# A change to a kernel

A Trainium2 kernel in raw Bass. Each change is traced through the code before it is run; then its result is given, and at the end why.

## The inputs

From the reference program:

~~~python
kernel_name = 'mk_gps_d1_gnn_r8_09e7db'
~~~

The reference program's inputs, by name, type and shape:

~~~text
x: float32 [6250, 512]
src: int32 [100000]
dst: int32 [100000]
L0_gnn_W_src: float32 [512, 512]
L0_gnn_b_src: float32 [512]
L0_gnn_W_dst: float32 [512, 512]
L0_gnn_b_dst: float32 [512]
L0_gnn_W_val: float32 [512, 512]
L0_gnn_b_val: float32 [512]
L0_gnn_attn_l: float32 [8, 64]
L0_gnn_attn_r: float32 [8, 64]
L0_mix_Wq: float32 [512, 512]
L0_mix_Wk: float32 [512, 512]
L0_mix_Wv: float32 [512, 512]
L0_mix_Wo: float32 [512, 512]
L0_mix_omega_q: float32 [64, 64]
L0_mix_omega_k: float32 [64, 64]
L0_ffn_gate_w: float32 [1, 512, 8]
L0_ffn_experts: float32 [8, 512, 512]
~~~

## The kernel

This version passes the check below. Parts that the changes do not touch are left out, as marked.

~~~python
import concourse.bass as bass
from concourse import mybir
from contextlib import ExitStack
FP32 = mybir.dt.float32
INT32 = mybir.dt.int32
BF16 = mybir.dt.bfloat16
ALU = mybir.AluOpType
ACT = mybir.ActivationFunctionType
AX = mybir.AxisListType
N, D = 6250, 512
E = 100000
H, F = 8, 64
P = 125
T = N // P
ET = E // P
KC = D // 128
GT = 2 * P
G = N // GT
C = H // 2
NCH = 16
CL = E // NCH
CT = CL // P
X = 8
CAP = N // X
SLOT = 112
XT = 7
# ... lines 27 to 35 stand in the diff
NB = -(-CT // TB)
EPS_LN = 1e-5
EPS_PHI = 1e-8
FCLAMP = 50.0
FAR = -1.0e30
BITS = 30
SINK = 8
SCALE = F ** -0.5
class Steps:
    def __init__(self, eng, sem, passed=None):
        self.passed = passed
        self.eng, self.sem, self.base, self.n, self.i, self.per = eng, sem, 0, 0, 0, 0
    def loop(self, i, per):
        if self.per == 0:
            self.base += self.n
        self.n, self.i, self.per = 0, i, per
    def end(self, trips):
        assert self.n == self.per, (self.n, self.per)
        self.base, self.n, self.i, self.per = self.base + trips * self.per, 0, 0, 0
    def done(self, ins, apart=False):
        self.n += 1
        ins.then_inc(self.sem, 1)
        self.eng.wait_ge(self.sem, self.i * self.per + self.base + self.n)
        if apart:
            self.eng.sem_inc(self.passed, 1)
def trips(eng, n, trip):
    trip(0)
    with eng.Fori(1, n) as i:
        trip(i)
def staggered(eng, stages, steps=None, per=0):
# ... lines 66 to 73 left out
    with eng.Fori(LAG, T) as c:
        if steps:
            steps.loop(c, per)
        for n, f in stages:
            f(c - n)
    if steps:
        steps.end(T)
# ... lines 81 to 84 left out
def gps_layer(nc, x, srcT, dstT, dst, W_src, b_src, W_dst, b_dst, W_val, b_val, attn_l, attn_r,
              Wq, Wk, Wv, Wo, omega_q, omega_k, gate_w, experts, out):
    ctx = ExitStack()
    with ctx:
        def sb(name, shape, dt=FP32):
            return ctx.enter_context(nc.sbuf_tensor(name, shape, dt))
        def sem(name):
            return ctx.enter_context(nc.semaphore(name))
        def dram(name, shape):
            return nc.dram_tensor(name, shape, FP32, kind="Internal").ap()
        el_tab = dram("el_tab", (N, H))
        er_tab = dram("er_tab", (N, H))
        val_tab = dram("val_tab", (N, D))
        xm_tab = dram("xm_tab", (N, D))
        x1_tab = dram("x1_tab", (N, D))
        er_starts = dram("er_starts", (E, H))
        start_tab = dram("start_tab", (P, T))
        ends_tab = dram("ends_tab", (128, 4))
        xs_tab = dram("xs_tab", (ROWS, D))
        y_tab = dram("y_tab", (ROWS + 1, D))
        R1 = sb("R1", [128, 26024])
        R2 = sb("R2", [128, 16384])
        xnT_all = R1[:, 0:KC * N].rearrange("p (k n) -> p k n", k=KC)
# ... lines 108 to 112 left out
        accd = R1[0:P, T * D:T * D + T * H].rearrange("p (t h) -> p t h", t=T)
        EW = R2[0:P, 0:ET * H].rearrange("p (t h) -> p t h", h=H)
# ... lines 115 to 117 left out
        ring = R2[0:P, 6400:6400 + RING * D].rearrange("p (s n) -> p s n", s=RING)
        ELP = R2[0:P, 0:ET * H].rearrange("p (g c h) -> p g c h", c=NCH, h=H)
        ert = R2[0:P, 8448:8448 + ET * H].rearrange("p (g c h) -> p g c h", c=NCH, h=H)
        scan_x = R2[:, 8448:8448 + CL]
        tops = R2[0:P, 14592:14592 + ET].bitcast(INT32)
        cthr = R2[0:P, 15400:15415]
        look = R2[0:P, 0:ET * H]
        exp_w = R2[:, 0:X * KC * D].rearrange("p (e k n) -> p e k n", e=X, k=KC)
        s_wsrc = R1[:, 0:2048].rearrange("p (k n) -> p k n", k=KC)
        s_wdst = R1[:, 2048:4096].rearrange("p (k n) -> p k n", k=KC)
        s_prod = R1[:, 4096:6144].rearrange("p (k n) -> p k n", k=KC)
        s_al = R1[:, 6144:6656]
        s_ar = R1[:, 6656:7168]
        s_bs = R1[:, 7168:7680]
        s_bd = R1[:, 7680:8192]
# ... lines 133 to 140 stand in the diff
        before = sb("before", [128, 128])
        omk = sb("omk", [128, 128])
        omq = sb("omq", [128, 128])
        half2 = sb("half2", [128, 2])
        bval = R2[0:P, 15616:16128]
        welr = R2[:, 16128:16192].rearrange("p (k n) -> p k n", k=KC)
        belr = R2[0:P, 16192:16208]
        gw = sb("gw", [128, KC, X])
        eps = sb("eps", [128, 1])
        kvb = R1[:, 25000:25512].rearrange("p (c n) -> p c n", c=C)
        kob = R1[:, 25512:26024].rearrange("p (c n) -> p c n", c=C)
# ... lines 152 to 158 stand in the diff
        xn = [wk(2048 + 1024 * b, 1024).rearrange("p (j n) -> p j n", j=2) for b in range(2)]
        elr_sb = [wk(a_, 32).rearrange("p (j n) -> p j n", j=2) for a_ in (4096, 6200)]
        st6 = wk(4128, 12).rearrange("p (j n) -> p j n", j=2)
        mv = wk(4140, 4).rearrange("p (j n) -> p j n", j=2)
        std = wk(4144, 2)
        rstd = wk(4146, 2)
        xT1 = [wk(4200 + 1000 * b, 1000) for b in range(2)]
        xT13 = [a_.rearrange("p (k n) -> p k n", k=KC) for a_ in xT1]
        xT = [wk(1000 * b, 1000).rearrange("p (k n) -> p k n", k=KC) for b in range(2)]
# ... lines 168 to 179 left out
        cand = wk(0, 64).rearrange("p (k c) -> p k c", k=NCH)
# ... lines 181 to 189 left out
        cmp = wk(3272, ET // 2)
# ... lines 191 to 195 left out
        den = wk(4150, H)
        xT6 = wk(4200, 500)
        xT63 = xT6.rearrange("p (k n) -> p k n", k=KC)
        gK, gA, gB, sel, win, pre, cnt_t, keep = [work[0:P, a_:a_ + T * X]
                                                  for a_ in (5100, 2600, 2200, 3000, 3400, 4000, 4400, 5500)]
        slot_s = sb("slot_s", [P, T], INT32)
        slot_g = sb("slot_g", [P, T], INT32)
        rcnt = sb("rcnt", [P, T])
        noff = sb("noff", [P, T])
        tb = [sb(f"tb{i}", [P, T]) for i in range(3)]
        sm = sb("sm", [P, 8, X])
        smi = sb("smi", [P, 4, X], INT32)
        xs = [work[0:SLOT, D * s:D * (s + 1)] for s in range(2)]
        xsT = [work[:, 1024 + 448 * s:1472 + 448 * s] for s in range(2)]
        ys = [work[0:SLOT, 2048 + D * s:2560 + D * s] for s in range(2)]
        yg = [R2[0:P, D * s:D * (s + 1)] for s in range(NF)]
        x1_all = acc
        ps = ctx.enter_context(nc.psum_tensor("ps", [128, 8, 512], FP32))
        def two(b, rows=128):
            return ps[0:rows, b:b + 2, 0:500]
        def chunk(b, k, lo, n, rows=128):
            return ps[0:rows, b + k // 2, (k % 2) * GT + lo:(k % 2) * GT + lo + n]
        names = """elr_params omega_params xn_ready xnT_ready elr_ready idx_loaded val_params proj_params consts_ready
# ... lines 219 to 226 stand in the diff
            gate_read gate_psum xn2_ready xn2_transposed col_ready col_psum cnt_ready cnt_psum pre_ready
            pre_psum xsT_copied y_psum act_step var_ready std_ready kexp_done qexp_done el_t_copied dst_read
            er_t_copied shifted dve_step dve_passed dve_misc""".split()
        S = {n: sem(n) for n in names}
        x_loaded = [sem(f"x_loaded{b}") for b in range(2)]
        elr_written = [sem(f"elr_written{b}") for b in range(2)]
        xT_kept = [sem(f"xT_kept{b}") for b in range(2)]
        xT_loaded = [sem(f"xT_loaded{b}") for b in range(2)]
# ... lines 235 to 242 stand in the diff
        def rows(tab, t):
            return tab[bass.ds(t * P, P), :]
        block = ctx.enter_context(nc.Block())
        @block.sync
        def _(sp_):
            eng = sp_
            wv4 = "(k p) n -> p k n"
            eng.dma_start(s_wsrc, W_src.rearrange(wv4, p=128)).then_inc(S["elr_params"], 16)
            eng.dma_start(s_wdst, W_dst.rearrange(wv4, p=128)).then_inc(S["elr_params"], 16)
# ... lines 252 to 256 left out
            def load_x(g, b, used):
                if used is not None:
                    eng.wait_ge(S["xn_ready"], used)
                for j in range(2):
                    eng.dma_start(x_in[b][0:P, j, :], rows(x, 2 * g + j)).then_inc(x_loaded[b], 16)
# ... lines 262 to 264 left out
            el_v = el_tab.rearrange("(t p) h -> p t h", p=P)
            er_v = er_tab.rearrange("(t p) h -> p t h", p=P)
            def store_logits(g, b):
                eng.wait_ge(S["elr_ready"], g + 1)
                eng.dma_start(el_v[:, bass.ds(2 * g, 2), :], elr_sb[b][0:P, :, 0:H]).then_inc(elr_written[b], 16)
                eng.dma_start(er_v[:, bass.ds(2 * g, 2), :], elr_sb[b][0:P, :, H:2 * H]).then_inc(elr_written[b], 16)
            load_x(0, 0, None)
            def trip(i):
                load_x(2 * i + 1, 1, 4 * i)
                keep_xT(2 * i, 0)
                if not isinstance(i, int):
                    store_logits(2 * i - 2, 0)
                load_x(2 * i + 2, 0, 4 * i + 2)
                keep_xT(2 * i + 1, 1)
                if not isinstance(i, int):
                    store_logits(2 * i - 1, 1)
            trip(0)
            eng.dma_start(src_i[:, :], srcT).then_inc(S["idx_loaded"], 16)
# ... lines 283 to 291 left out
            with nc.allow_non_contiguous_dma(reason="32-byte rows"):
                with eng.Fori(1, G // 2) as i:
# ... lines 294 to 300 left out
                eng.dma_start(look[:, 0:T * H].rearrange("p (t h) -> p t h", h=H), er_v).then_inc(S["er_back"], 16)
                eng.dma_start(smi[0:NCH, 0, 0:1], dst.rearrange("(c r) -> c r", c=NCH)[:, 0:1]).then_inc(S["er_back"], 16)
# ... lines 303 to 305 left out
            for b in range(2):
                eng.wait_ge(elr_written[b], 32 * (G // 2 + 1 - b))
            def load_xT(g, b, used):
                if used is not None:
                    eng.wait_ge(S["v_psum"], used)
                eng.dma_start(xT[b], xnT_all[:, :, bass.ds(g * GT, GT)]).then_inc(xT_loaded[b], 16)
            def store_val(g, b):
                for j in range(2):
# ... lines 314 to 326 stand in the diff
                eng.wait_ge(val_written[j], 16 * G)
            eng.wait_ge(S["er_started"], 16 * (T + 1))
            eng.dma_start(R2[0:P, 8448:8448 + ET * H], er_starts.rearrange("(p r) h -> p (r h)", p=P)).then_inc(S["ert_loaded"], 16)
            def trip(g):
                for j in range(2):
                    eng.wait_ge(xm_out[j], 16 * g)
                    eng.dma_start(xm[0:P, j, :], rows(x, 2 * g + j)).then_inc(xm_in[j], 16)
                for j in range(2):
                    eng.wait_ge(S["xm_ready"], 2 * g + j + 1)
                    eng.dma_start(rows(xm_tab, 2 * g + j), xm[0:P, j, :]).then_inc(xm_out[j], 16)
            trips(eng, G, trip)
# ... lines 338 to 341 left out
            for c in range(NCH):
                eng.dma_start(scan_m[H * c:H * c + H, :].bitcast(INT32), dst[c * CL:(c + 1) * CL].partition_broadcast(H)).then_inc(S["dst_loaded"], 16)
# ... lines 344 to 346 left out
            with nc.allow_non_contiguous_dma(reason="ends of chunks"):
                for c in range(NCH):
                    eng.dma_start(cand[H * c:H * c + H, :, :], ends_tab.rearrange("(k h) c -> h k c", h=H)).then_inc(S["ends_written"], 16)
            eng.wait_ge(S["segmax_ready"], 1)
            def hold(sem_, value):
                eng.wait_ge(sem_, value)
                eng.sem_inc(S["sp_passed"], 1)
            def load_xm(t):
                hold(S["xm_back"], 16 * t)
                eng.dma_start(xmb[0:P, bass.ds(t % 4, 1), :].rearrange("p a n -> p (a n)"), rows(xm_tab, t)).then_inc(S["xm_back"], 16)
            def store_x1(t):
                hold(S["x1_ready"], t + 1)
                hold(S["x1_kept"], 16 * t)
                eng.dma_start(rows(x1_tab, t), xmb[0:P, bass.ds(t % 4, 1), :].rearrange("p a n -> p (a n)")).then_inc(S["x1_kept"], 16)
# ... lines 361 to 364 left out
            with eng.Fori(4, T) as t:
# ... lines 366 to 375 left out
            def load_xs(n, s):
                eng.dma_start(xs[s], xs_tab[bass.ds(n * SLOT, SLOT), :]).then_inc(xs_loaded[s], 16)
            def store_y(n, s):
                eng.wait_ge(S["y_ready"], n + 1)
                eng.dma_start(y_tab[bass.ds(n * SLOT, SLOT), :], ys[s]).then_inc(y_out[s], 16)
# ... lines 381 to 383 left out
            def trip(i, back=True):
                for s in range(2):
                    n = 2 * i + s
                    eng.wait_ge(S["xs_transposed"], n + 1)
                    load_xs(n + 2, s)
                    if back:
                        eng.dma_start(x1_all[:, bass.ds(n, 1), :].rearrange("p a n -> p (a n)"), rows(x1_tab, n)).then_inc(S["x1_back"], 16)
                    store_y(n, s)
            trips(eng, T // 2, trip)
            with eng.Fori(T // 2, NT // 2 - 1) as i:
# ... lines 394 to 396 left out
            def trip(t):
                eng.wait_ge(S["out_ready"], t + 1)
                eng.dma_start(rows(out, t), x1_all[:, bass.ds(t, 1), :].rearrange("p a n -> p (a n)")).then_inc(S["out_done"], 16)
            trips(eng, T, trip)
            eng.wait_ge(S["out_done"], 16 * T)
        @block.gpsimd
        def _(eng):
            st = Steps(eng, S["pool_step"], S["pool_passed"])
            for t_ in (omk, omq):
                st.done(eng.memset(t_[:, :], 0.0))
            eng.sem_inc(S["consts_ready"], 1)
            for t_ in (ident, halves, half2, before):
                st.done(eng.memset(t_[:, :], 0.0))
            for t_ in (kvb, kob, kvacc):
# ... lines 411 to 420 left out
            eng.sem_inc(S["consts_ready"], 1)
            node, start, nxt = noff[:, :], tb[0][:, :], tb[1][:, :]
            eng.dma_start(tops, dstT[0, :].partition_broadcast(P)).then_inc(S["tops_loaded"], 16)
            st.done(eng.memset(look, 0.0))
            eng.dma_start(er_starts.rearrange("(p r) h -> p (r h)", p=P), look).then_inc(S["tops_loaded"], 16)
            st.done(eng.iota(node, pattern=[[P, T]], base=0, channel_multiplier=1, allow_small_or_imprecise_dtypes=True))
            st.done(eng.memset(nxt, float(E)))
            st.done(eng.iota(cthr, pattern=[[CL, NCH - 1]], base=CL, channel_multiplier=0, allow_small_or_imprecise_dtypes=True))
            eng.sem_inc(S["node_ready"], 1)
            for n, tab_ in enumerate((dstT[0:1, :].rearrange("o (a b) -> (o a) b", b=MIDS), dst.rearrange("(a b) -> a b", b=P))):
                w_ = tab_.shape[1]
                eng.wait_ge(S["row_ready"], n + 1)
                for t in range(T):
                    eng.indirect_dma_start(out=look[:, w_ * t:w_ * t + w_].bitcast(INT32), out_offset=None, in_=tab_,
                                           in_offset=bass.IndirectOffsetOnAxis(ap=slot_g[:, t:t + 1], axis=0)).then_inc(S["looked_up"], 16)
# ... lines 436 to 442 left out
            eng.indirect_dma_start(out=sm[0:NCH, 0, :], out_offset=None, in_=er_tab[:, :],
                                   in_offset=bass.IndirectOffsetOnAxis(ap=smi[0:NCH, 0, 0:1], axis=0)).then_inc(S["chunk_er"], 16)
            for t in range(T):
                eng.indirect_dma_start(out=er_starts[:, :], out_offset=bass.IndirectOffsetOnAxis(ap=slot_s[:, t:t + 1], axis=0),
                                       in_=look[:, t * H:t * H + H], in_offset=None,
                                       bounds_check=E - 1, oob_is_err=False).then_inc(S["er_started"], 16)
            eng.wait_ge(S["chunk_er"], 16)
            eng.wait_ge(S["er_started"], 16 * T)
            eng.dma_start(er_starts[0:NCH, :], sm[0:NCH, 0, :]).then_inc(S["er_started"], 16)
# ... lines 452 to 485 stand in the diff
            st.done(eng.memset(one125[:, :], float(P)))
            st.done(eng.memset(zrow[:, :], 0.0))
            st.done(eng.iota(thr[:, :], pattern=[[0, 1]], base=P, channel_multiplier=P, allow_small_or_imprecise_dtypes=True))
            st.done(eng.iota(sm[:, 4, :], pattern=[[XR, X]], base=0, channel_multiplier=0, allow_small_or_imprecise_dtypes=True))
# ... lines 490 to 528 stand in the diff
                eng.indirect_dma_start(out=xs_tab[:, :], out_offset=bass.IndirectOffsetOnAxis(ap=slot_s[:, t:t + 1], axis=0),
                                       in_=acc[:, t, :], in_offset=None,
                                       bounds_check=ROWS - 1, oob_is_err=False).then_inc(S["scattered"], 16)
            NT = X * XT
            for s in range(2):
                eng.wait_ge(y_out[s], 16 * (NT // 2))
            for t in range(T):
                if t >= NF:
                    eng.wait_ge(S["out_ready"], t - NF + 1)
                eng.indirect_dma_start(out=yg[t % NF], out_offset=None, in_=y_tab[:, :],
                                       in_offset=bass.IndirectOffsetOnAxis(ap=slot_g[:, t:t + 1], axis=0))\
                    .then_inc(yg_loaded[t % NF // 2], 16)
        @block.tensor
        def _(pe):
            pe.sem_inc(S["tile_free"], RING)
            pe.sem_inc(S["onehot_free"], 2)
            pe.sem_inc(S["acc_free"], 2)
# ... lines 546 to 548 left out
            pe.wait_ge(S["welr_ready"], 1)
# ... lines 550 to 567 left out
            def trip(i):
                turn(2 * i, 0, 2 * i - 1)
                logits(2 * i - 1, 1)
                turn(2 * i + 1, 1, 2 * i)
                logits(2 * i, 0)
            with pe.Fori(1, G // 2) as i:
# ... lines 574 to 630 left out
            def trip(i):
                group(2 * i, 0, i)
                group(2 * i + 1, 1, i)
            trips(pe, G // 2, trip)
# ... lines 635 to 638 left out
            def attention(g):
# ... lines 640 to 642 left out
                for c in range(C):
                    last = mm(chunk(2, c, 0, GT), kob[:, c, :], xnT_all[:, c, bass.ds(g * GT, GT)])
# ... lines 645 to 647 left out
                pe.wait_ge(S["xm_ready"], 2 * g)
                for j in range(2):
                    for c in range(C):
                        last = mm(ps[0:P, 4 + j, :], attnT3[:, c, j * P:j * P + P], w_o[:, c, :], c == 0, c == C - 1)
                    last.then_inc(S["wo_psum"], 1)
            attention(0)
            attention(1)
            output(0)
            with pe.Fori(2, G) as g:
# ... lines 657 to 663 stand in the diff
                    if k >= 2:
                        pe.wait_ge(S[copied], k - 1)
                    for g in range(TB * k, min(TB * k + TB, CT)):
                        last = pe.transpose(ps[:, b0 + k % 2, (g % TB) * P:(g % TB) * P + P], tab_[:, g, :, :].rearrange("p c h -> p (c h)"),
                                            ident[0:P, 0:P])
                    last.then_inc(S["seg_t_psum"], 1)
            pe.wait_ge(S["negdst_ready"], 1)
            pe.wait_ge(S["iota_ready"], 1)
            mm(ps[0:T, 4, 0:ET // 2], ones[0:1, 0:T], negdst[0:1, :].rearrange("p (u s) -> p u s", s=2)[:, :, 0]).then_inc(S["f_psum"], 1)
            pe.wait_ge(S["cmp_ready"], 1)
            mm(ps[0:1, 5, 0:T], cnt[0:T, 1:2], ident[0:T, 0:T]).then_inc(S["hi_psum"], 1)
            for k in range(NB):
                pe.wait_ge(S["weights_ready"], k + 1)
                if k >= 2:
                    pe.wait_ge(S["weights_kept"], k - 1)
                for g in range(TB * k, min(TB * k + TB, CT)):
# ... lines 680 to 682 left out
            pe.wait_ge(S["weights_kept"], NB)
            zb16 = zrow.bitcast(BF16)
            def block_sums(c):
                lo = pe.value_load(hi_tab[0:1, bass.ds(c, 1)], min_val=0, max_val=ET // 2 - 1)
                hi = pe.value_load(hi_tab[0:1, bass.ds(c + 1, 1)], min_val=0, max_val=ET // 2 - 1)
                a = c % 2
                pe.wait_ge(S["acc_free"], c + 1)
                o512 = ps[0:P, bass.ds(2 * a, 1), :].rearrange("p a n -> p (a n)")
                o8 = ps[0:P, bass.ds(2 * a + 1, 1), 0:H].rearrange("p a n -> p (a n)")
                mm(o512, zb16[0:1, 0:P], zb16[0:1, 0:D], True, False)
                mm(o8, zb16[0:1, 0:P], zb16[0:1, 0:H], True, False)
                def tiles(u, lastone):
                    for s in range(2):
# ... lines 696 to 698 left out
                        m = mm(o512, onehot[s][0:P, :], ring[:, bass.ds((2 * u + s) % RING, 1), :].rearrange("p a n -> p (a n)"), False, stop)
                        if not lastone:
                            m.then_inc(S["tile_free"], 1)
                        mm(o8, onehot[s][0:P, :], EW[:, bass.ds(2 * u + s, 1), :].rearrange("p a n -> p (a n)"), False, stop)\
                            .then_inc(S["onehot_free"], 1)
                with pe.If(lo < hi):
                    with pe.Fori(lo, hi) as u:
# ... lines 706 to 720 left out
            def trip(i):
                pe.wait_ge(S["col_ready"], i + 1)
                mm(ps[0:P, 0, 0:X], ones[0:P, 0:P], sm[:, 0, :]).then_inc(S["col_psum"], 1)
            trips(pe, SINK, trip)
            def trip(i):
                pe.wait_ge(S["cnt_ready"], i + 1)
                mm(ps[0:P, 1, 0:X], ones[0:P, 0:P], sm[:, 1, :]).then_inc(S["cnt_psum"], 1)
            trips(pe, BITS + 1, trip)
# ... lines 729 to 733 left out
            def turn_xs(n, s):
                pe.wait_ge(xs_loaded[s], 16 * (n // 2 + 1))
                pe.wait_ge(S["xsT_copied"], max(n - 1, 0) if isinstance(n, int) else n - 1)
# ... lines 737 to 739 left out
            def product(n, s, e_):
                pe.wait_ge(S["xsT_copied"], n + 1)
                pe.wait_ge(S["y_ready"], max(n - 1, 0) if isinstance(n, int) else n - 1)
# ... lines 743 to 746 left out
            def trip(i, final=False):
                for m in range(2 * XT):
                    if not (final and m == 2 * XT - 1):
                        turn_xs(i * 2 * XT + m + 1, (m + 1) % 2)
                    product(i * 2 * XT + m, m % 2, 2 * i + m // XT)
            turn_xs(0, 0)
            trip(0)
            with pe.Fori(1, X // 2 - 1) as i:
# ... lines 755 to 757 left out
        def _(act):
# ... lines 759 to 776 left out
            with act.Fori(1, G // 2) as i:
# ... lines 778 to 809 left out
            def trip(g):
                group(g)
            trips(act, G, trip)
            for k in range(NB):
                act.wait_ge(S["seg_t_psum"], k + 1)
                n = min(TB, CT - TB * k) * P
                fn(scan_e[:, TB * k * P:TB * k * P + n], ps[:, k % 2, 0:n], ACT.Copy).then_inc(S["el_t_copied"], 1)
            act.wait_ge(S["dst_read"], 1)
            m3 = scan_m.rearrange("q (p g) -> q g p", g=CT)
            for k in range(NB):
                act.wait_ge(S["seg_t_psum"], NB + k + 1)
                n = min(TB, CT - TB * k)
                fn(m3[:, TB * k:TB * k + n, :], ps[:, 2 + k % 2, 0:n * P].rearrange("q (g p) -> q g p", g=n), ACT.Copy).then_inc(S["er_t_copied"], 1)
            for k in range(NB):
# ... lines 824 to 826 left out
            act.wait_ge(S["iota_ready"], 1)
            act.wait_ge(S["hi_ready"], 1)
            def onehots(u, c):
                for s in range(2):
# ... lines 831 to 833 left out
                    act.wait_ge(S["onehot_free"], k2 + 1)
# ... lines 835 to 839 left out
            def block_onehots(c):
                lo = act.value_load(hi_tab[0:1, bass.ds(c, 1)], min_val=0, max_val=ET // 2 - 1)
                hi = act.value_load(hi_tab[0:1, bass.ds(c + 1, 1)], min_val=0, max_val=ET // 2 - 1)
                with act.If(lo < hi):
                    with act.Fori(lo, hi) as u:
                        onehots(u + 1, c)
                if not isinstance(c, int) or c >= 4:
# ... lines 847 to 849 left out
                if not isinstance(c, int) or c < T - 1:
                    onehots(hi, c + 1)
                return hi
            def copy_sums(c, hi):
                act.wait_ge(S["onehot_free"], 2 * (hi + c) + 2 + 2)
# ... lines 855 to 857 left out
                fn(accd[:, bass.ds(c, 1), :].rearrange("p a n -> p (a n)"), ps[0:P, bass.ds(2 * a + 1, 1), 0:H].rearrange("p a n -> p (a n)"), ACT.Copy)\
                    .then_inc(S["acc_free"], 1)
# ... lines 860 to 864 left out
            def last_xn2(c):
                if isinstance(c, int) and c >= T - 4:
                    copy_xn2(c)
            staggered(act, ((0, lambda c: copy_sums(c, block_onehots(c))), (2, deviation2), (4, last_xn2)))
            def trip(i):
                for s in range(2):
                    n = 2 * i + s
                    act.wait_ge(S["xs_transposed"], n + 1)
                    act.wait_ge(S["y_psum"], max(n - 1, 0) if isinstance(n, int) else n - 1)
                    fn(xsT[s], ps[:, 4 + s, 0:KC * SLOT], ACT.Copy).then_inc(S["xsT_copied"], 1)
            trips(act, X * XT // 2, trip)
        @block.vector
        def _(v):
            st = Steps(v, S["dve_step"], S["dve_passed"])
            v.wait_ge(S["elr_params"], 96)
            for w_, a_, o_ in ((s_wsrc, s_al, 0), (s_wdst, s_ar, H)):
                st.done(v.tensor_tensor(out=s_prod, in0=w_, in1=a_.unsqueeze(1).to_broadcast([128, KC, D]), op=ALU.mult))
                st.done(v.tensor_reduce(out=welr[:, :, o_:o_ + H], in_=s_prod.rearrange("p k (h f) -> p k h f", h=H), axis=AX.X, op=ALU.add))
            for b_, a_, o_ in ((s_bs, s_al, 0), (s_bd, s_ar, H)):
                st.done(v.tensor_tensor(out=b_, in0=b_, in1=a_, op=ALU.mult))
                st.done(v.tensor_reduce(out=belr[:, o_:o_ + H], in_=b_[0:P, :].rearrange("p (h f) -> p h f", h=H), axis=AX.X, op=ALU.add))
            v.sem_inc(S["welr_ready"], 1)
            def norm(g, b, u):
                v.wait_ge(x_loaded[b], 32 * (u + 1))
                for j in range(2):
                    st.done(v.bn_stats(out=st6[0:P, j, :], in_=x_in[b][0:P, j, :]), apart=True)
# ... lines 891 to 896 left out
            def add_bias(g, b, u):
                v.wait_ge(S["elr_psum"], g + 1)
                v.wait_ge(elr_written[b], 32 * u)
                v.tensor_tensor(out=elr_sb[b][0:P, :, :], in0=ps[0:P, 4, 0:32].rearrange("p (j n) -> p j n", j=2),
                                in1=belr[:, :].unsqueeze(1).to_broadcast([P, 2, 2 * H]), op=ALU.add).then_inc(S["elr_ready"], 1)
            def trip(i):
                st.loop(i, 8)
                for b in range(2):
                    v.wait_ge(S["xn_transposed"], 4 * i)
                    norm(2 * i + b, b, i)
                    if not isinstance(i, int) or i > 0:
                        add_bias(2 * i + b - 2, b, i - 1)
            node, start, nxt, tmp = noff[:, :], tb[0][:, :], tb[1][:, :], tb[2][:, :]
            def below(row, n, out_):
                l3 = look[:, 0:T * n].rearrange("p (t n) -> p t n", n=n)
                st.done(v.tensor_tensor(out=l3, in0=row, in1=node.unsqueeze(2).to_broadcast([P, T, n]), op=ALU.is_lt))
                st.done(v.tensor_reduce(out=out_, in_=l3, axis=AX.X, op=ALU.add))
            def look_at(n):
                return look[:, 0:T * n].bitcast(INT32).rearrange("p (t n) -> p t n", n=n)
            def first_top():
                v.wait_ge(S["node_ready"], 1)
                v.wait_ge(S["tops_loaded"], 32)
# ... lines 919 to 922 left out
                v.sem_inc(S["row_ready"], 1)
            def first_tile():
                v.wait_ge(S["looked_up"], 16 * T)
# ... lines 926 to 929 left out
                v.sem_inc(S["row_ready"], 1)
            def first_edge():
                v.wait_ge(S["looked_up"], 32 * T)
                below(look_at(P), P, tmp)
                st.done(v.scalar_tensor_tensor(out=start, in0=start, scalar=float(P), in1=tmp, op0=ALU.mult, op1=ALU.add))
                v.sem_inc(S["row_ready"], 1)
            def first_row():
                c3 = look[:, 0:T * (NCH - 1)].rearrange("p (t n) -> p t n", n=NCH - 1)
                st.done(v.tensor_tensor(out=c3, in0=start.unsqueeze(2).to_broadcast([P, T, NCH - 1]),
                                        in1=cthr.unsqueeze(1).to_broadcast([P, T, NCH - 1]), op=ALU.is_ge))
                st.done(v.tensor_reduce(out=tmp, in_=c3, axis=AX.X, op=ALU.add))
                v.wait_ge(S["starts_moved"], 48)
                st.done(v.tensor_tensor(out=nxt, in0=start, in1=nxt, op=ALU.is_lt))
                st.done(v.tensor_scalar(start, start, float(NCH), float(-E), ALU.mult, ALU.add))
                st.done(v.scalar_tensor_tensor(out=start, in0=tmp, scalar=float(1 - NCH * CL), in1=start, op0=ALU.mult, op1=ALU.add))
                st.done(v.tensor_tensor(out=start, in0=start, in1=nxt, op=ALU.mult))
                st.done(v.tensor_scalar(slot_s[:, :], start, float(E), None, ALU.add))
                v.sem_inc(S["row_ready"], 1)
            trip(0)
            st.end(1)
# ... lines 950 to 952 left out
            st.end(2)
            for step_, lo_, hi_ in ((first_tile, 2, 6), (first_edge, 6, 11), (first_row, 11, G // 2)):
                st.n -= 8 * lo_
                with v.Fori(lo_, hi_) as i:
                    trip(i)
                st.end(hi_)
# ... lines 959 to 971 left out
            def trip(g):
                st.loop(g, 3)
                def values(j):
                    v.wait_ge(S["vg_psum"], 2 * g + j + 1)
                    v.wait_ge(val_written[j], 16 * g)
                    v.tensor_tensor(out=vout[:, j, :], in0=ps[0:P, 2, :], in1=bval[:, :], op=ALU.add).then_inc(S["vg_read"], 1)
                values(0)
                for j in range(2):
                    v.wait_ge(S["fk_psum"], 2 * g + j + 1)
                    v.wait_ge(S["kv_psum"], g)
                    v.tensor_scalar(phi[0:P, j, :], ps[0:P, 4, :], FCLAMP, None, ALU.min).then_inc(S["fk_read"], 1)
                    v.tensor_scalar(nk[0:P, j, :], ps[0:P, 7, 0:H], EPS_PHI * EPS_PHI, None, ALU.max).then_inc(S["fk_read"], 1)
                for j in range(2):
                    v.wait_ge(S["kexp_done"], 4 * g + 2 * j + 2)
                    st.done(v.tensor_scalar(nk[0:P, j, :], nk[0:P, j, :], EPS_PHI, None, ALU.max))
                    p3 = phi[0:P, j, :].rearrange("p (h m) -> p h m", h=H)
                    v.tensor_tensor(out=p3, in0=p3, in1=nk[0:P, j, :].unsqueeze(2).to_broadcast([P, H, F]), op=ALU.mult)\
                        .then_inc(S["phi_ready"], 1)
                values(1)
                v.wait_ge(S["kv_psum"], g + 1)
                v.wait_ge(S["kv_added"], g)
                v.tensor_tensor(out=kvacc[:, :, :], in0=kvacc[:, :, :], in1=ps[:, 5:7, 0:258], op=ALU.add).then_inc(S["kv_added"], 1)
                v.wait_ge(S["fq_psum"], g + 1)
                v.tensor_scalar(ts, two(0), FCLAMP, None, ALU.min).then_inc(S["fq_read"], 1)
                v.wait_ge(S["lq_psum"], g + 1)
                v.tensor_scalar(ts2, two(2), EPS_PHI * EPS_PHI, None, ALU.max).then_inc(S["lq_read"], 1)
                v.wait_ge(S["qexp_done"], 2 * g + 2)
                st.done(v.tensor_scalar(ts2, ts2, EPS_PHI, None, ALU.max))
                v.tensor_tensor(out=xnT_all[:, :, bass.ds(g * GT, GT)], in0=ts3, in1=ts23, op=ALU.mult).then_inc(S["phiq_ready"], 1)
# ... lines 1001 to 1006 stand in the diff
                for c in range(C):
                    v.tensor_copy(kob[h_, c, h_], kv4[h_, c, 128:129].to_broadcast([F, F])).then_inc(S["dve_misc"], 1)
                v.tensor_copy(kvb[h_, :, h_], kv4[h_, :, h_]).then_inc(S["kvb_ready"], 4)
            v.wait_ge(S["dve_misc"], 2 * C)
            def divide(g):
                v.wait_ge(S["qkv_psum"], g + 1)
                st.done(v.reciprocal(rq.rearrange("p (b n) -> p b n", b=2), two(2)))
                v.wait_ge(S["wo_psum"], 2 * g)
# ... lines 1015 to 1023 left out
            with v.Fori(1, G) as g:
                st.loop(g, 1)
                divide(g)
                add_x(g - 1)
            st.end(G)
# ... lines 1029 to 1031 left out
            v.sem_inc(S["negdst_ready"], 1)
            v.wait_ge(S["dst_loaded"], 16 * NCH)
            st.done(v.tensor_copy(scan_d, scan_m.bitcast(INT32)))
            v.sem_inc(S["dst_read"], 1)
            st.done(v.tensor_tensor(out=scan_p[:, 1:CL], in0=scan_d[:, 1:CL], in1=scan_d[:, 0:CL - 1], op=ALU.is_equal))
            st.done(v.memset(scan_p[:, 0:1], 0.0))
            v.wait_ge(S["er_t_copied"], NB)
            st.done(v.tensor_tensor_scan(out=scan_x, data0=scan_p[:, 0:CL], data1=scan_m, initial=0.0, op0=ALU.mult, op1=ALU.add))
            v.wait_ge(S["el_t_copied"], NB)
# ... lines 1041 to 1048 left out
            v.sem_inc(S["ends_ready"], 1)
            v.wait_ge(S["f_psum"], 1)
            v.wait_ge(S["iota_ready"], 1)
            st.done(v.tensor_scalar(cmp[0:T, :], ps[0:T, 4, 0:ET // 2], thr[0:T, :], 0.0, ALU.add, ALU.is_gt))
            st.done(v.tensor_reduce(out=cnt[0:T, 0:1], in_=cmp[0:T, :], axis=AX.X, op=ALU.add))
            st.done(v.tensor_scalar(cnt[0:T, 1:2], cnt[0:T, 0:1], -1.0, 0.0, ALU.add, ALU.max))
            v.sem_inc(S["cmp_ready"], 1)
# ... lines 1056 to 1058 left out
            v.sem_inc(S["hi_ready"], 1)
            v.wait_ge(S["ends_written"], 16 * (NCH + 1))
            cd = cand.rearrange("p k (a b) -> p (k a) b", b=2)
            for side, edge in ((0, scan_d[:, 0:1]), (1, scan_d[:, CL - 1:CL])):
                st.done(v.tensor_scalar(candv, cd[:, :, 0], edge, FAR, ALU.not_equal, ALU.mult))
                st.done(v.tensor_tensor(out=candv, in0=candv, in1=cd[:, :, 1], op=ALU.add))
                st.done(v.tensor_reduce(out=cfl[:, side:side + 1], in_=candv, axis=AX.X, op=ALU.max))
                st.done(v.tensor_scalar(scan_m, scan_d, edge, FAR, ALU.not_equal, ALU.mult))
                st.done(v.scalar_tensor_tensor(out=scan_e, in0=scan_m, scalar=cfl[:, side:side + 1], in1=scan_e, op0=ALU.add, op1=ALU.max))
            v.sem_inc(S["segmax_ready"], 1)
            for k in range(NB):
# ... lines 1070 to 1072 left out
            ew_v = EW.rearrange("p (c g) h -> p g c h", c=NCH)
            for k in range(NB):
                v.wait_ge(S["weights_psum"], k + 1)
                n = min(TB, CT - TB * k)
                v.tensor_copy(ew_v[:, TB * k:TB * k + n, :, :], ps[0:P, 6 + k % 2, 0:n * 128].rearrange("p (g c h) -> p g c h", g=n, c=NCH))\
                    .then_inc(S["weights_kept"], 1)
            v.wait_ge(S["weights_kept"], NB)
            def messages(u):
                for s in range(2):
                    v.wait_ge(S["vals_ready"], 2 * u + s + 1)
                    r3 = ring[:, bass.ds((2 * u + s) % RING, 1), :].rearrange("p a (h f) -> p (a h) f", h=H)
                    w_ = EW[:, bass.ds(2 * u + s, 1), :].rearrange("p a h -> p (a h)").unsqueeze(2).to_broadcast([P, H, F])
                    v.tensor_tensor(out=r3, in0=r3, in1=w_, op=ALU.mult).then_inc(S["msg_ready"], 1)
            def block_messages(c):
                lo = v.value_load(hi_tab[0:1, bass.ds(c, 1)], min_val=0, max_val=ET // 2 - 1)
                hi = v.value_load(hi_tab[0:1, bass.ds(c + 1, 1)], min_val=0, max_val=ET // 2 - 1)
                with v.If(lo < hi):
                    with v.Fori(lo, hi) as u:
# ... lines 1091 to 1105 left out
            def make_x1(t):
                v.wait_ge(S["acc_free"], t + 3)
# ... lines 1108 to 1111 left out
                a3 = a1.rearrange("p (h f) -> p h f", h=H)
                st.done(v.tensor_tensor(out=a3, in0=a3, in1=den[0:P, :].unsqueeze(2).to_broadcast([P, H, F]), op=ALU.mult))
# ... lines 1114 to 1116 left out
                v.sem_inc(S["dve_passed"], 1)
                st.done(v.bn_stats(out=st6[0:P, 0, :], in_=slot_of(t)), apart=True)
# ... lines 1119 to 1133 left out
            def trip(i):
                st.loop(i, 6)
                st.done(v.tensor_tensor(out=te(gB), in0=te(gK), in1=over_e(sa[:, :]), op=ALU.mult))
                st.done(v.tensor_reduce(out=sm[:, 0, :], in_=et(gB), axis=AX.X, op=ALU.add))
                v.sem_inc(S["col_ready"], 1)
                v.wait_ge(S["col_psum"], i + 1)
                st.done(v.reciprocal(sm[:, 2, :], ps[0:P, 0, 0:X]))
                st.done(v.tensor_tensor(out=te(gB), in0=te(gK), in1=over_t(sm[:, 2, :]), op=ALU.mult))
                st.done(v.tensor_reduce(out=sr[:, :], in_=te(gB), axis=AX.X, op=ALU.add))
                st.done(v.reciprocal(sa[:, :], sr[:, :]))
            trips(v, SINK, trip)
            st.end(SINK)
# ... lines 1146 to 1149 left out
            def trip(i):
                st.loop(i, 6)
                st.done(v.tensor_tensor(out=trial, in0=cur, in1=bit, op=ALU.bitwise_or))
                st.done(v.tensor_tensor(out=te(sel), in0=te(gA), in1=over_t(trial.bitcast(FP32)), op=ALU.is_ge))
                st.done(v.tensor_reduce(out=sm[:, 1, :], in_=et(sel), axis=AX.X, op=ALU.add))
                v.sem_inc(S["cnt_ready"], 1)
                v.wait_ge(S["cnt_psum"], i + 1)
                st.done(v.scalar_tensor_tensor(out=hit, in0=ps[0:P, 1, 0:X], scalar=float(CAP), in1=bit, op0=ALU.is_ge, op1=ALU.mult))
                st.done(v.tensor_tensor(out=cur, in0=cur, in1=hit, op=ALU.bitwise_or))
                st.done(v.tensor_scalar(bit, bit, 0.5, None, ALU.mult))
            trips(v, BITS, trip)
            st.end(BITS)
# ... lines 1162 to 1164 left out
            st.done(v.tensor_reduce(out=sm[:, 1, :], in_=et(sel), axis=AX.X, op=ALU.add))
            v.sem_inc(S["cnt_ready"], 1)
# ... lines 1167 to 1171 left out
            def rank(r):
                v.sem_inc(S["pre_ready"], 1)
# ... lines 1174 to 1183 left out
            st.done(v.tensor_reduce(out=rcnt[:, :], in_=te(sel), axis=AX.X, op=ALU.add))
# ... lines 1185 to 1187 left out
            st.done(v.tensor_reduce(out=sr[:, :], in_=te(win), axis=AX.X, op=ALU.add))
# ... lines 1189 to 1195 left out
            st.done(v.tensor_reduce(out=sr[:, :], in_=te(pre), axis=AX.X, op=ALU.add))
            st.done(v.tensor_tensor(out=noff[:, :], in0=noff[:, :], in1=lose[:, :], op=ALU.mult))
            st.done(v.tensor_tensor(out=slot_s[:, :], in0=noff[:, :], in1=sr[:, :], op=ALU.add))
            st.done(v.scalar_tensor_tensor(out=slot_g[:, :], in0=lose[:, :], scalar=float(ROWS), in1=sr[:, :], op0=ALU.mult, op1=ALU.add))
            v.sem_inc(S["slots_ready"], 1)
            def trip(i):
                for s in range(2):
                    n = 2 * i + s
                    v.wait_ge(S["y_psum"], n + 1)
                    v.wait_ge(y_out[s], 16 * i)
                    v.tensor_copy(ys[s], ps[0:SLOT, 6 + s, :]).then_inc(S["y_ready"], 1)
            trips(v, X * XT // 2, trip)
            v.wait_ge(S["x1_back"], 16 * T)
            def trip(i):
                for s in range(NF):
                    v.wait_ge(yg_loaded[s // 2], 32 * (i + 1))
                    x_ = x1_all[:, bass.ds(NF * i + s, 1), :].rearrange("p a n -> p (a n)")
                    v.scalar_tensor_tensor(out=x_, in0=yg[s], scalar=rcnt[:, bass.ds(NF * i + s, 1)], in1=x_, op0=ALU.mult, op1=ALU.add)\
                        .then_inc(S["out_ready"], 1)
            trips(v, T // NF, trip)
# ... lines 1216 to 1218 left out
def kernel(**inputs):
# ... lines 1220 to 1226 left out
    for name in ("src", "dst"):
        laid[name + "T"] = _np.ascontiguousarray(_np.asarray(inputs[name]).reshape(ET, P).T)
# ... lines 1229 to 1232 left out
    args.append(nc.dram_tensor("out_0_dram", (N, D), _mybir.dt.float32, kind="ExternalOutput").ap())
# ... lines 1234 to 1236 left out
~~~

## The check

Each version is built for the chip and then run in the instruction-level simulator with its race detector on. The run must end, and the outputs must be finite and agree with the reference within bounds. A version can fail by a data race, a semaphore race, a deadlock, NaN or inf, wrong values, a read of memory that it has not written, or a refusal by the build. The simulator fills memory that was never written with NaN and refuses most reads of bytes that still belong to an earlier tile.

## Change 1, to the kernel above

~~~diff
--- before.py
+++ after.py
@@ -27,9 +27,10 @@
 XR = SLOT * XT
 ROWS = X * XR
 RING = 16
+PAIRS = RING // 2
+BEHIND = 3
 LAG = 5
 NF = 10
-HR = 10
 TOPS = 25
 MIDS = ET // TOPS
 TB = 4
@@ -133,8 +134,6 @@
         src_i = sb("src_i", [P, ET], INT32)
         dst_i = sb("dst_i", [P, ET], INT32)
         negdst = sb("negdst", [P, ET])
-        pidx = sb("pidx", [P, 2, HR], INT32)
-        vidx = sb("vidx", [P, RING], INT32)
         ident = sb("ident", [128, 128])
         ones = sb("ones", [128, 128])
         halves = sb("halves", [128, 128])
@@ -152,7 +151,6 @@
         kvacc = sb("kvacc", [128, 2, 258])
         hi_tab = sb("hi_tab", [1, T + 1], INT32)
         work = sb("work", [128, 6400])
-        pring = work[0:P, 6072:6072 + 2 * HR * H].rearrange("p (a n) -> p a n", a=2)
         def wk(a, n):
             return work[:, a:a + n]
         x_in = [wk(1024 * b, 1024).rearrange("p (j n) -> p j n", j=2) for b in range(2)]
@@ -219,8 +217,8 @@
             row_ready er_back elr_psum v_psum vg_read lq_psum wo_loaded er_started ert_loaded xm_ready wo_psum
             attn_ready dst_loaded ends_ready ends_written segmax_ready sp_passed xm_back x1_ready x1_kept
             xn2_kept block_summed experts_loaded scattered y_ready xs_transposed x1_back out_ready out_done
-            pool_step pool_passed tops_loaded node_ready looked_up starts_moved chunk_er logits_kept iota_ready
-            zero_written weights_kept tile_free vals_ready slots_ready onehot_free acc_free welr_ready
+            pool_step pool_passed tops_loaded node_ready looked_up starts_moved chunk_er logits_in iota_ready
+            zero_written pads_written weights_kept tile_free vals_ready slots_ready onehot_free acc_free welr_ready
             xn_transposed v_ones fq_read kt_psum lq_read vg_psum v_copied fk_read fk_psum kt_copied qt_psum
             phi_ready kv_added kv_psum qt_copied fq_psum kvb_ready phiq_ready qkv_psum seg_t_psum negdst_ready
             f_psum cmp_ready hi_psum weights_ready weights_psum hi_ready msg_ready onehot_ready xT6_ready
@@ -235,8 +233,7 @@
         val_written = [sem(f"val_written{j}") for j in range(2)]
         xm_in = [sem(f"xm_in{j}") for j in range(2)]
         xm_out = [sem(f"xm_out{j}") for j in range(2)]
-        logits_in = [sem(f"logits_in{h_}") for h_ in range(2)]
-        gathered = [sem(f"gathered{q}") for q in range(4)]
+        gathered = [sem(f"gathered{q}") for q in range(PAIRS)]
         xs_loaded = [sem(f"xs_loaded{s}") for s in range(2)]
         y_out = [sem(f"y_out{s}") for s in range(2)]
         yg_loaded = [sem(f"yg_loaded{s}") for s in range(NF // 2)]
@@ -314,13 +311,21 @@
                     eng.wait_ge(S["vg_read"], 2 * g + j + 1)
                     eng.dma_start(rows(val_tab, 2 * g + j), vout[:, j, :]).then_inc(val_written[j], 16)
             load_xT(0, 0, None)
+            def zero_xs(t):
+                eng.dma_start(rows(xs_tab, t), kob[0:P, :, :].rearrange("p c n -> p (c n)")).then_inc(S["zero_written"], 16)
             def trip(i):
                 load_xT(2 * i + 1, 1, 4 * i)
                 store_val(2 * i, 0)
+                zero_xs(4 * i)
+                zero_xs(4 * i + 1)
                 load_xT(2 * i + 2, 0, 4 * i + 2)
                 store_val(2 * i + 1, 1)
+                zero_xs(4 * i + 2)
+                zero_xs(4 * i + 3)
             trips(eng, G // 2, trip)
             store_val(G - 1, 0)
+            for t in range(T - 2, T):
+                zero_xs(t)
             eng.wait_ge(S["lq_psum"], G)
             eng.dma_start(w_o, Wo.rearrange(wv4, p=128)).then_inc(S["wo_loaded"], 16)
             for j in range(2):
@@ -452,34 +457,9 @@
             eng.wait_ge(S["idx_loaded"], 32)
             for b in range(2):
                 eng.wait_ge(xT_kept[b], 16 * (G // 2 + 1 - b))
-            BC = CT // HR
-            def gather_logits(i, b):
-                h_ = b % 2
-                st.done(eng.tensor_copy(pidx[:, h_, :], src_i[:, bass.ds((2 * BC * i + b) * HR, HR)]), apart=True)
-                for q in range(HR):
-                    eng.indirect_dma_start(out=pring[:, h_, q * H:q * H + H], out_offset=None, in_=el_tab[:, :],
-                                           in_offset=bass.IndirectOffsetOnAxis(ap=pidx[:, h_, q:q + 1], axis=0))\
-                        .then_inc(logits_in[h_], 16)
-            def keep_logits(i, b):
-                g0 = (b % BC) * HR
-                st.done(eng.tensor_copy(ELP[:, g0:g0 + HR, bass.ds(2 * i + b // BC, 1), :].rearrange("p g c h -> p g (c h)"),
-                                        pring[:, b % 2, :].rearrange("p (g h) -> p g h", h=H)))
-            def trip(i):
-                for b in range(2 * BC):
-                    if b >= 2 or not isinstance(i, int):
-                        eng.wait_ge(logits_in[b % 2], 16 * HR * (BC * i + b // 2))
-                        keep_logits(i, b - 2)
-                    gather_logits(i, b)
-            trip(0)
-            st.n -= 4 * BC
-            with eng.Fori(1, NCH // 2) as i:
-                st.loop(i, 4 * BC)
-                trip(i)
-            st.end(NCH // 2)
-            for b in range(2):
-                eng.wait_ge(logits_in[b], 16 * HR * BC * NCH // 2)
-                keep_logits(NCH // 2, b - 2)
-            eng.sem_inc(S["logits_kept"], 1)
+            for t in range(ET):
+                eng.indirect_dma_start(out=ELP[:, t % CT, t // CT, :], out_offset=None, in_=el_tab[:, :],
+                                       in_offset=bass.IndirectOffsetOnAxis(ap=src_i[:, t:t + 1], axis=0)).then_inc(S["logits_in"], 16)
             eng.wait_ge(S["xm_ready"], 2 * G)
             eng.wait_ge(S["wo_psum"], 2 * G)
             st.done(eng.iota(iota_f[0:P, :], pattern=[[1, P]], base=0, channel_multiplier=0, allow_small_or_imprecise_dtypes=True))
@@ -490,39 +470,29 @@
             st.done(eng.iota(noff[:, :], pattern=[[P, T]], base=ROWS, channel_multiplier=1, allow_small_or_imprecise_dtypes=True))
             eng.sem_inc(S["iota_ready"], 1)
             zb = zrow[0:P, :]
-            eng.dma_start(xs_tab[N:ROWS, :], zb[0:ROWS - N, :]).then_inc(S["zero_written"], 16)
-            eng.dma_start(y_tab[ROWS:ROWS + 1, :], zb[0:1, :]).then_inc(S["zero_written"], 16)
+            eng.dma_start(xs_tab[N:ROWS, :], zb[0:ROWS - N, :]).then_inc(S["pads_written"], 16)
+            eng.dma_start(y_tab[ROWS:ROWS + 1, :], zb[0:1, :]).then_inc(S["pads_written"], 16)
             for j in range(2):
                 eng.wait_ge(val_written[j], 16 * G)
-            def quarter(i, q):
-                eng.wait_ge(S["tile_free"], RING * i + 4 * q + 4)
-                st.done(eng.tensor_copy(vidx[:, 4 * q:4 * q + 4], src_i[:, bass.ds(RING * i + 4 * q, 4)]), apart=True)
-                for s in range(4 * q, 4 * q + 4):
-                    eng.indirect_dma_start(out=ring[:, s, :], out_offset=None, in_=val_tab[:, :],
-                                           in_offset=bass.IndirectOffsetOnAxis(ap=vidx[:, s:s + 1], axis=0))\
-                        .then_inc(gathered[q], 16)
-            def report(q, n):
-                eng.wait_ge(gathered[q], 64 * n)
-                eng.sem_inc(S["vals_ready"], 4)
-            def trip(i):
-                eng.dma_start(rows(xs_tab, i), zb).then_inc(S["zero_written"], 16)
-                st.loop(i, 4)
-                for q in range(4):
-                    quarter(i, q)
-                    if isinstance(i, int) and q == 0:
-                        eng.wait_ge(S["weights_kept"], NB)
-                        report(0, 1)
-                    elif isinstance(i, int) and q == 1:
-                        pass
-                    elif q >= 1:
-                        report(q - 1, i + 1)
-                    elif not isinstance(i, int):
-                        report(3, i)
-            assert ET // RING == T
-            trips(eng, T, trip)
-            st.end(T)
-            report(3, ET // RING)
-            eng.wait_ge(S["zero_written"], 16 * (T + 2))
+            def gather_pair(u):
+                for s in range(2):
+                    eng.indirect_dma_start(out=ring[:, (2 * u + s) % RING, :], out_offset=None, in_=val_tab[:, :],
+                                           in_offset=bass.IndirectOffsetOnAxis(ap=src_i[:, 2 * u + s:2 * u + s + 1], axis=0))\
+                        .then_inc(gathered[u % PAIRS], 16)
+            def report(u):
+                eng.wait_ge(gathered[u % PAIRS], 32 * (u // PAIRS + 1))
+                eng.sem_inc(S["vals_ready"], 2)
+            for u in range(ET // 2):
+                if u == 2:
+                    eng.wait_ge(S["weights_kept"], NB)
+                eng.wait_ge(S["tile_free"], 2 * u + 2)
+                gather_pair(u)
+                if u >= BEHIND:
+                    report(u - BEHIND)
+            for u in range(ET // 2 - BEHIND, ET // 2):
+                report(u)
+            eng.wait_ge(S["zero_written"], 16 * T)
+            eng.wait_ge(S["pads_written"], 32)
             eng.wait_ge(S["slots_ready"], 1)
             eng.wait_ge(S["xn2_kept"], T)
             for t in range(T):
@@ -657,7 +627,7 @@
                 attention(g)
                 output(g - 1)
             output(G - 1)
-            pe.wait_ge(S["logits_kept"], 1)
+            pe.wait_ge(S["logits_in"], 16 * ET)
             pe.wait_ge(S["ert_loaded"], 16)
             for first, tab_, b0, copied in ((0, ELP, 0, "el_t_copied"), (NB, ert, 2, "er_t_copied")):
                 for k in range(NB):
@@ -1001,6 +971,7 @@
             trips(v, G, trip)
             st.end(G)
             v.wait_ge(S["kv_added"], G)
+            v.wait_ge(S["zero_written"], 16 * T)
             kv4 = kvacc[:, :, :].rearrange("p b (q n) -> p (b q) n", n=129)
             for r in range(2):
                 h_ = slice(F * r, F * r + F)
~~~

### Trace

**Step 1. The diff, hunk by hunk.**
- Constants: `PAIRS` = 8 and `BEHIND` = 3 are added; `HR` goes.
- SBUF: `pidx`, `vidx` and `pring` are dropped.
- Semaphores: `logits_kept` and the two-entry `logits_in` list become `S["logits_in"]`; `pads_written` is new; `gathered` grows from 4 to 8.
- Sync: `zero_xs(t)` copies `kob` to 125 rows of `xs_tab`, with `zero_written`.
- Pool, logits: 800 gathers go straight into `ELP`, indexed by `src_i`.
- Pool, pads and values: pad DMAs use `pads_written`; values are gathered in pairs into `ring`, and `xs_tab` is no longer zeroed here.
- PE: waits `logits_in` at 16*ET.
- Vector: waits `zero_written` at 16*T before `kob` is filled.

**Step 2. Names and space.** The printed uses of `logits_kept` were the Pool increment and the PE wait; both are replaced. SBUF only shrinks. Semaphores grow by three (7 become 10); the printed names are far below the Trainium skill's 256 per core. T = 50, ET = 800, CT = 50, ROWS = 6272.

**Step 3. Does `zero_xs` cover rows 0 to 6249 exactly once?** The trips run i = 0..11, with t = 4i..4i+3: trip 0 gives 0..3, trip 6 gives 24..27, trip 11 gives 44..47. Then `range(T - 2, T)` gives 48 and 49. That is 50 DMAs, so `zero_written` ends at 800 = 16*T, which both waiters demand. Rows end at 6250, and the pads take `xs_tab[N:ROWS]`, disjoint from them. The source is [125, 512], the destination [125, 512].

**Step 4. Is `kob` written and zero when sync first reads it?** Pool's `for t_ in (kvb, kob, kvacc)` loop comes before `node_ready`; its body is left out, but `kob` needs zeros off the diagonal blocks anyway, since Vector copies only `kob[h_, c, h_]`. Sync's first `zero_xs` follows `store_val(0, 0)`, which waits `vg_read` at 1. Vector increments `vg_read` in `values`, after `first_top`, which has `v.wait_ge(S["node_ready"], 1)`. Pool increments `node_ready` after those constants, and `Steps.done` waits for each of its instructions to complete. The chain Pool → Vector → sync closes the read from printed lines. `kob` is R1 columns 25512..26023, while `xnT_all` ends at 25000, so the transposed activations do not touch it.

**Step 5. Can Vector overwrite `kob` while a zero DMA still reads it?** Vector's `v.wait_ge(S["zero_written"], 16 * T)` stands before the loop over r that writes `kob`. The target is the full total, so shared increments cannot meet it early: the skill says only the full 16 of each DMA means its data has landed, and here every increment is needed. No cycle follows: sync needs `v_psum` and `vg_read` at 2G at most, all produced in the value phase before this wait.

**Step 6. Logit addresses.** Old column (10i + b)*10 + q went to group (b%5)*10 + q, chunk 2i + b//5. With t = 100i + 10b + q, t%50 and t//50 give the same. Samples: t = 0 gives (0, 0), t = 437 gives (37, 8), t = 799 gives (49, 15). The target slice is [125, 8], the index column `src_i[:, t:t+1]`; `idx_loaded` is awaited at 32 just above.

**Step 7. Does dropping `pidx` and `pring` lose an order?** The old Pool copies into `ELP` had no cross-engine wait of their own beyond those before the loop; only `logits_in`, the gathers' own. `ELP` shares R2 0..6399 with `look`. The scatters reading `look` are awaited by `eng.wait_ge(S["er_started"], 16 * T)`. Destinations are distinct per t, so 800 DMAs in flight do not overlap. No printed line writes `src_i` again. PE reads `ELP` after 12800 = 16*800, the whole total. `EW`, written later over the same bytes, follows from PE's transposes.

**Step 8. Does an unthrottled run of 800 gathers jam Pool's rings?** Each gather moves 125 short rows. The skill warns that too many descriptors for the carveout can hang complex patterns, but it gives no limit on successive small DMAs, and the engines drain them without any semaphore. A residual risk, not a fault found.

**Step 9. Pool no longer waits for logits before the iotas.** The waits `xm_ready` and `wo_psum` at 2G stay, and they guard the work buffers. Step counting goes on: without loops `st.n` simply rises by one per instruction, and the base stays consistent.

**Step 10. Ring against `ert`.** `ert` and `scan_x` begin at column 8448. Pairs 0 and 1 fill slots 0..3, columns 6400..8447. At u = 2, `eng.wait_ge(S["weights_kept"], NB)` precedes slot 4 at 8448. PE's transposes and the scan come before those weights. The boundary is exact.

**Step 11. Slot reuse.** `tile_free` starts at 16. u = 0 needs 2, u = 7 needs 16, u = 8 needs 18: pair 0 freed by both its matmuls. u = 200 needs 402, so pairs to 192 are freed; u = 399 needs 800, pairs to 391. PE withholds the increment only on a block's last, shared pair; that pair is visited again by the next block's loop, which frees it.

**Step 12. Semaphore reuse on `gathered`.** Pair u waits 32*(u//8 + 1). Pair u+8 is issued after `report(u)`, which runs at trip u+3, so one pair is in flight per semaphore. The last, u = 399, waits 32*50 = 1600 on `gathered[7]`. Reports 397..399 follow the loop; `vals_ready` reaches 800.

**Step 13. Can the lag deadlock?** When Pool blocks at pair u for pair u-8, reports through u-4 are out: four pairs ahead of the one awaited. The old quarters, blocked at k, had reported through k-2 and awaited k-4: eight tiles, also four pairs. Finer waits never report later in the worst case. Before u = 2 no report is made, and `weights_kept` does not depend on values.

**Step 14. Later readers.** The scatter waits `zero_written` at 800 and `pads_written` at 32, so both kinds of zero rows precede it, and the `y_tab` pad row precedes its gathers.

**Step 15. Weighing.** No fault was found. The riskiest new access is the sync read of `kob`, closed by `node_ready` through `vg_read` before and by Vector's `zero_written` wait after. What remains is the long unthrottled gather run and left-out lines. The forecast is a pass.

Verdict before the run: it passes the check (chance of passing: 83 in 100).

### Result

The version passed the check. It also gave the right result on a Trainium2 chip.

## Why change 1 passed

A near version failed with a data race:

~~~text
RaceCondition: Single-core race (core 0)
READ(R2) without proper synchronization with prior op WRITE(R2) that updates gathered2 to 16, but this READ only waited on gathered2 >= 0. The prior op is SDMA packets on SWDGE queue 0 (qPoolDynamic) engines 2,3,4,5,6 (#963 on engine 0).
Prior Instruction I-3637 :  PL DMACopy out=[dt.float32@R2_set+8448:[[16384, 125], [1, 512]]] in=[dt.float32@val_tab_set:[[512, 6250], [1, 512]], dt.int32@src_i_set+4:[[800, 125], [1, 1]], R[Pool_last_index_3635]] queue=qPoolDynamic mode=Copy oob_is_err=True cce_op=AluOpType.bypass single_packet=False ant_dge_precooked=False  update:S[gathered2]+=16
[cut]
~~~

From that version to this one:

~~~diff
--- before.py
+++ after.py
@@ -482,8 +482,8 @@
             def report(u):
                 eng.wait_ge(gathered[u % PAIRS], 32 * (u // PAIRS + 1))
-                if u == 0:
-                    eng.wait_ge(S["weights_kept"], NB)
                 eng.sem_inc(S["vals_ready"], 2)
             for u in range(ET // 2):
+                if u == 2:
+                    eng.wait_ge(S["weights_kept"], NB)
                 eng.wait_ge(S["tile_free"], 2 * u + 2)
                 gather_pair(u)
~~~

The change could most easily have broken where `ring` crosses into `ert` and `scan_x`. Slots 0 to 3 fill R2 columns 6400 to 8447. Slot 4, the first of pair 2, starts at 8448, where both `ert` and `scan_x` begin. For pairs 0 to 7 `tile_free` holds nothing back, since it starts at `RING` = 16.

The line that keeps it right is `eng.wait_ge(S["weights_kept"], NB)` under `if u == 2`, ahead of `gather_pair(2)`. `weights_kept` reaches NB only after Vector has copied every weight out of PSUM. By then PE's transposes of `ert` and Vector's scan are behind.

The near version had that wait inside `report(0)`. With `BEHIND` = 3, `report(0)` runs at u = 3, after `gather_pair(3)`, so pairs 2 and 3 were issued unguarded. Its message fits: the write goes to `R2_set+8448`, indexed by `src_i_set+4`, and updates `gathered2`, so t = 4 and u = 2. The reader had waited only for `gathered2 >= 0`. The message does not name the reader; it is likely PE's transpose of `ert` or a Vector read of `scan_x`.

The rule comes from the message: a read of bytes that a DMA writes needs proper synchronization with that write, here by a wait. The overlap comes from the code.

The trace in hindsight. The forecast was right. Step 10 decided it: slot 4 at column 8448, with the wait placed at u = 2.

Step 4 is false in "closes the read from printed lines". The call of `first_top` and the body of the `(kvb, kob, kvacc)` loop are left out, so the order before the first `zero_xs` is only likely from print.

Step 11's "visited again by the next block's loop" also rests on left-out PE lines, and step 9's "guard the work buffers" on unseen layout. The other counts hold on recount: 800 for `zero_written`, 12800 for `logits_in`, 1600 on `gathered[7]`, 800 for `vals_ready`.

Step 8's doubt about 800 gathers without a throttle is settled for this kernel by the simulator's pass and, separately, by the right result on the chip.

To carry over. When a DMA ring shares memory with earlier data and its reports trail its gathers, find the first slot that reaches the shared bytes and check that the guarding wait stands before that gather is issued, not before its report.
